# Phase A statistics reworked: strip-wise column sums on the tensor engine, PSUM handed over through ScalarE, and each group's epilogue deferred into the next group

A Trainium2 kernel in raw Bass for eight cores, reviewed for correctness before it was run.

## The reference

~~~python
import numpy as np
import jax
import jax.numpy as jnp
def _softmax(x, axis=-1):
    return jax.nn.softmax(x, axis=axis)
def _gelu(x):
    return jax.nn.gelu(x, approximate=True)
def _silu(x):
    return jax.nn.silu(x)
def _sigmoid(x):
    return jax.nn.sigmoid(x)
def _layernorm(x, axis=-1, eps=1e-5):
    m = jnp.mean(x, axis=axis, keepdims=True)
    v = jnp.var(x, axis=axis, keepdims=True)
    return (x - m) / jnp.sqrt(v + eps)
def _scatter_add(tgt, idx, src, axis=0):
    return tgt.at[idx].add(src)
def _segment_sum(src, seg, n):
    return jax.ops.segment_sum(src, seg, n)
kernel_name = 'mk_sandwich_d1_jaxref_4096_2bb5d5'
def setup_inputs(seed: int = 0):
    np.random.seed(seed)
    _w = jnp.asarray
    def _L0_attn_setup():
        import jax, jax.numpy as jnp
        import numpy as np
        B, S, HID = (1, 2048, 4096)
        H, HK, D = (32, 8, 128)
        L = D // 4
        key = jax.random.key(seed)
        ks = jax.random.split(key, 7)
        s = 0.02
        return {'hidden_states': jax.random.normal(ks[0], (B, S, HID), jnp.float32), 'Wq': jax.random.normal(ks[1], (H * D, HID), jnp.float32) * s, 'Wk_down': jax.random.normal(ks[2], (HK * L, HID), jnp.float32) * s, 'Wv_down': jax.random.normal(ks[3], (HK * L, HID), jnp.float32) * s, 'Wk_up': jax.random.normal(ks[4], (HK * D, HK * L), jnp.float32) * s, 'Wv_up': jax.random.normal(ks[5], (HK * D, HK * L), jnp.float32) * s, 'Wo': jax.random.normal(ks[6], (HID, H * D), jnp.float32) * s}
    _L0_attn_in = _L0_attn_setup()
    def _L0_ffn_setup():
        import jax, jax.numpy as jnp
        import numpy as np
        R = 16
        NUM_EXPERTS = 8
        TOP_K = 2
        LORA_ALPHA = 32
        SCALING = LORA_ALPHA / R
        key = jax.random.key(seed)
        ks = jax.random.split(key, 6)
        d_in, d_out = (4096, 4096)
        x = jax.random.normal(ks[0], (4, 2048, d_in), dtype=jnp.float32)
        W_base = jax.random.normal(ks[1], (d_out, d_in), dtype=jnp.float32) * 0.02
        b_base = jax.random.normal(ks[2], (d_out,), dtype=jnp.float32) * 0.02
        W_router = jax.random.normal(ks[3], (NUM_EXPERTS, d_in), dtype=jnp.float32) * 0.01
        A = jax.random.normal(ks[4], (NUM_EXPERTS, R, d_in), dtype=jnp.float32) * 0.02
        B = jax.random.normal(ks[5], (NUM_EXPERTS, d_out, R), dtype=jnp.float32) * 0.02
        return {'x': x, 'W_base': W_base, 'b_base': b_base, 'W_router': W_router, 'A': A, 'B': B}
    _L0_ffn_in = _L0_ffn_setup()
    _d = {
        "L0_attn_hidden_states": _L0_attn_in["hidden_states"],
        "L0_attn_Wq": _L0_attn_in["Wq"],
        "L0_attn_Wk_down": _L0_attn_in["Wk_down"],
        "L0_attn_Wv_down": _L0_attn_in["Wv_down"],
        "L0_attn_Wk_up": _L0_attn_in["Wk_up"],
        "L0_attn_Wv_up": _L0_attn_in["Wv_up"],
        "L0_attn_Wo": _L0_attn_in["Wo"],
        "L0_ffn_W_base": _L0_ffn_in["W_base"],
        "L0_ffn_b_base": _L0_ffn_in["b_base"],
        "L0_ffn_W_router": _L0_ffn_in["W_router"],
        "L0_ffn_A": _L0_ffn_in["A"],
        "L0_ffn_B": _L0_ffn_in["B"],
    }
    _x0 = _d["L0_attn_hidden_states"]
    _d["L0_attn_hidden_states"] = jax.random.normal(jax.random.fold_in(jax.random.key(seed), 1), (4, 2048, 4096), dtype=_x0.dtype)
    del _x0
    return _d
def reference(L0_attn_hidden_states, L0_attn_Wq, L0_attn_Wk_down, L0_attn_Wv_down, L0_attn_Wk_up, L0_attn_Wv_up, L0_attn_Wo, L0_ffn_W_base, L0_ffn_b_base, L0_ffn_W_router, L0_ffn_A, L0_ffn_B):
    def _L0_attn_ref(hidden_states, Wq, Wk_down, Wv_down, Wk_up, Wv_up, Wo):
        import jax, jax.numpy as jnp
        import numpy as np
        B, S, HID = (1, 2048, 4096)
        H, HK, D = (32, 8, 128)
        L = D // 4
        b, s, _ = hidden_states.shape
        q = (hidden_states @ Wq.T).reshape(b, s, H, D).transpose(0, 2, 1, 3)
        kc = (hidden_states @ Wk_down.T).reshape(b, s, HK, L).transpose(0, 2, 1, 3)
        vc = (hidden_states @ Wv_down.T).reshape(b, s, HK, L).transpose(0, 2, 1, 3)
        lat = jnp.concatenate([kc, vc], axis=-1).reshape(b, s, HK * 2 * L)
        k_cmp, v_cmp = jnp.split(lat, 2, axis=-1)
        k = (k_cmp @ Wk_up.T).reshape(b, s, HK, D).transpose(0, 2, 1, 3)
        v = (v_cmp @ Wv_up.T).reshape(b, s, HK, D).transpose(0, 2, 1, 3)
        n_rep = H // HK
        k = jnp.repeat(k, n_rep, axis=1)
        v = jnp.repeat(v, n_rep, axis=1)
        scale = 1.0 / jnp.sqrt(jnp.asarray(D, hidden_states.dtype))
        scores = jnp.einsum('bhqd,bhkd->bhqk', q, k) * scale
        causal = jnp.tril(jnp.ones((s, s), dtype=bool))
        scores = jnp.where(causal, scores, jnp.asarray(-1000000000.0, scores.dtype))
        attn = jax.nn.softmax(scores, axis=-1)
        out = jnp.einsum('bhqk,bhkd->bhqd', attn, v)
        out = out.transpose(0, 2, 1, 3).reshape(b, s, H * D)
        return out @ Wo.T
    def _L0_ffn_ref(x, W_base, b_base, W_router, A, B):
        import jax, jax.numpy as jnp
        import numpy as np
        R = 16
        NUM_EXPERTS = 8
        TOP_K = 2
        LORA_ALPHA = 32
        SCALING = LORA_ALPHA / R
        orig_shape = x.shape
        d_in = x.shape[-1]
        x_flat = x.reshape(-1, d_in)
        logits = x_flat @ W_router.T
        probs = jax.nn.softmax(logits, axis=-1)
        topk_probs, topk_idx = jax.lax.top_k(probs, TOP_K)
        topk_probs = topk_probs / jnp.sum(topk_probs, axis=-1, keepdims=True)
        onehot = jax.nn.one_hot(topk_idx, NUM_EXPERTS, dtype=x.dtype)
        combine = jnp.einsum('nk,nke->ne', topk_probs, onehot)
        h = jnp.einsum('nd,erd->ner', x_flat, A)
        hw = h * combine[:, :, None]
        expert_out = jnp.einsum('ner,eor->no', hw, B) * SCALING
        base_out = x_flat @ W_base.T + b_base
        out = base_out + expert_out
        return out.reshape(*orig_shape[:-1], W_base.shape[0])
    x = L0_attn_hidden_states
    x = x + _layernorm(_L0_attn_ref(_layernorm(x, axis=-1), L0_attn_Wq, L0_attn_Wk_down, L0_attn_Wv_down, L0_attn_Wk_up, L0_attn_Wv_up, L0_attn_Wo), axis=-1)
    x = x + _layernorm(_L0_ffn_ref(_layernorm(x, axis=-1), L0_ffn_W_base, L0_ffn_b_base, L0_ffn_W_router, L0_ffn_A, L0_ffn_B), axis=-1)
    return x
~~~

## The kernel before

This version passed the check below.

Parts that the change does not touch are left out, as marked.

~~~python
import numpy as np
import ml_dtypes
import concourse.bass as bass
import concourse.mybir as mybir
from concourse.bass_utils import run_bass_kernel_spmd
from contextlib import ExitStack
F32 = mybir.dt.float32
BF16 = mybir.dt.bfloat16
I32 = mybir.dt.int32
AF = mybir.ActivationFunctionType
ALU = mybir.AluOpType
AX = mybir.AxisListType
AP = bass.AP
NPBF = ml_dtypes.bfloat16
D = 4096
S = 2048
HK, H, DH = 8, 32, 128
EPS = 1e-5
ISQ = float(1.0 / np.sqrt(128.0))
NSLOT = 12
KV0, KVS, KVC = 4096, 4112, 37120
class Sem:
    def __init__(self, handle):
        self.h, self.n = handle, 0
class Queue:
    def __init__(self, sem):
        self.sem, self.jobs, self.passed = sem, [], {}
    def _waits(self, tokens):
        need = {}
        for tok in tokens:
            if tok is not None and self.passed.get(tok[0], 0) < tok[1]:
                self.passed[tok[0]] = tok[1]
                need[tok[0]] = tok[1]
        return list(need.items())
    def do(self, fn, *after, tell=True):
        waits = self._waits(after)
        if tell:
            self.sem.n += 1
        self.jobs.append((waits, fn, (self.sem, 1) if tell else None))
        return (self.sem, self.sem.n) if tell else None
    def dma(self, fn, sem, *after):
        waits = self._waits(after)
# ... lines 43 to 45 left out
    def wait(self, *after):
        self.jobs.append((self._waits(after), None, None))
    def emit(self, eng):
        for waits, fn, sig in self.jobs:
            for sem, val in waits:
                eng.wait_ge(sem.h, val)
            if fn is not None:
                ins = fn(eng)
                if sig is not None:
                    ins.then_inc(sig[0].h, sig[1])
def head_units():
    units = []
    for half in range(2):
        for i in range(4 * half + 4):
# ... lines 60 to 62 left out
            if n > 256:
                units.append((half, [(i, 0, q0, n, 0, diag)]))
                units.append((half, [(i, 1, q0, n, 0, diag)]))
            else:
                units.append((half, [(i, 0, q0, n, 0, diag), (i, 1, q0, n, n, diag)]))
    return units
class Program:
    def __init__(self):
        nc = bass.Bass("TRN2", target_bir_lowering=False)
        self.nc = nc
        self.stack = ExitStack()
        ext = lambda n, s, d=F32, k="ExternalInput": nc.dram_tensor(n, s, d, kind=k).ap()
# ... lines 75 to 88 left out
        X, K, W, M = base, base + 65536, base + 139776, base + 188928
        M2, C = M + 16384, M + 20480
        at = lambda n, cols, d, off: nc.alloc_sbuf_tensor_at(n, [128, cols], d, offset=off)
        self.XO = at("XO", 32768, BF16, X)
        self.AU = at("AU", 32768, BF16, X)
        self.FU = at("FU", 32768, BF16, X)
        self.XT = at("XT", 32768, BF16, K)
        self.WKU = at("WKU", 4096, BF16, K)
        self.SQ = at("SQ", 4096, BF16, K + 65536)
        self.KV = at("KV", KVC, BF16, K)
        self.AT = at("AT", 32768, BF16, K)
        self.X3T = at("X3T", 32768, BF16, K)
        self.WRA = at("WRA", 4352, BF16, K + 65536)
        self.RING = at("RING", 2048 * NSLOT, BF16, W)
        self.LAT = at("LAT", 8192, BF16, W + 8 * 4096)
        self.TMP = at("TMP", 2048, F32, M)
        self.QT = at("QT", 3072, BF16, M)
        self.QSQ = at("QSQ", 1024, BF16, M + 6144)
        self.RSTD = at("RSTD", 1024, F32, M + 8192)
        self.MEAN = at("MEAN", 512, F32, M + 12288)
        self.RSO = at("RSO", 512, F32, M + 14336)
        self.ON = at("ON", 1024, BF16, M + 12288)
        self.STG = at("STG", 4096, F32, M)
        self.OUT = at("OUT", 4096, F32, W)
        self.HWT = at("HWT", 1024, BF16, M + 12288)
        self.HWR = at("HWR", 512, BF16, M + 14336)
        self.SML = at("SML", 256, F32, M + 15360)
        self.MSQ = at("MSQ", 512, F32, M2)
        self.PRB = at("PRB", 2048, BF16, M2)
        self.BT = at("BT", 2048, BF16, M2)
        self.SQS = at("SQS", 1024, BF16, M2 + 2048)
        self.ID = at("ID", 128, BF16, C)
        self.MSK = at("MSK", 256, BF16, C + 256)
        self.ONE = at("ONE", 128, BF16, C + 768)
        self.BN = at("BN", 384, F32, C + 1024)
        self.ST = at("ST", 208, F32, C + 2560)
        self.PP = [self.stack.enter_context(nc.psum_tensor(f"ps{i}", [128, 1024], F32)) for i in range(4)]
        sem = lambda n: Sem(self.stack.enter_context(nc.semaphore(n)))
        self.PE, self.ACT, self.DVE, self.POOL, self.SP = (
            Queue(sem(n)) for n in ("s_pe", "s_act", "s_dve", "s_pool", "s_sp"))
        self.ring_sem = [sem(f"s_ring{i}") for i in range(NSLOT)]
        self.x_sem = [sem(f"s_x{i}") for i in range(32)]
        self.wku_sem, self.cst_sem, self.wra_sem = sem("s_wku"), sem("s_cst"), sem("s_wra")
        self.bt_sem = [sem(f"s_bt{i}") for i in range(2)]
        self.xq_sem = [sem(f"s_own{i}") for i in range(4)]
        self.out_sem = [sem(f"s_out{i}") for i in range(7)]
        self.unit = 0
        self.landed = []
        self.free = {b: () for b in range(8)}
    def bk(self, b, off=0, n=512, rows=128):
        return self.PP[b // 2][0:rows, 512 * (b % 2) + off:512 * (b % 2) + off + n]
    def st(self, c, n=1):
        return self.ST[:, c:c + n]
    def next_unit(self, *after):
        n = self.unit
        if n >= 192:
# ... lines 145 to 147 left out
        slot = n % NSLOT
        self.landed.append(self.POOL.dma(
            lambda e: e.dma_start(out=self.RING[:, 2048 * slot:2048 * (slot + 1)], in_=src),
            self.ring_sem[slot], *after))
    def rsqrt_steps(self, v, y, t, n, *after):
        DVE = self.DVE
        V, Y, T = self.st(v, n), self.st(y, n), self.st(t, n)
        a = DVE.do(lambda e: e.tensor_scalar(out=V, in0=V, scalar1=EPS, scalar2=None, op0=ALU.add), *after)
        a = DVE.do(lambda e: e.tensor_scalar(out=Y.bitcast(I32), in0=V.bitcast(I32), scalar1=-0.5,
                                             scalar2=float(0x5F3759DF), op0=ALU.mult, op1=ALU.add), a)
        for _ in range(2):
            a = DVE.do(lambda e: e.tensor_tensor(out=T, in0=Y, in1=Y, op=ALU.mult), a)
            a = DVE.do(lambda e: e.tensor_tensor(out=T, in0=T, in1=V, op=ALU.mult), a)
            a = DVE.do(lambda e: e.tensor_scalar(out=T, in0=T, scalar1=-0.5, scalar2=1.5, op0=ALU.mult, op1=ALU.add), a)
            a = DVE.do(lambda e: e.tensor_tensor(out=Y, in0=Y, in1=T, op=ALU.mult), a)
        return a
    def consts(self):
        SP, DVE = self.SP, self.DVE
        SP.dma(lambda e: e.dma_start(out=self.ID[:], in_=self.id_h[:]), self.cst_sem)
        self.cst = SP.dma(lambda e: e.dma_start(out=self.MSK[:], in_=self.msk_h[:]), self.cst_sem)
        self.ones = DVE.do(lambda e: e.memset(self.ONE[:], 1.0))
        DVE.do(lambda e: e.memset(self.st(0), EPS))
        self.eps = DVE.do(lambda e: e.memset(self.st(1), 1.0))
    def phase_a(self):
        PE, ACT, DVE, POOL = self.PE, self.ACT, self.DVE, self.POOL
        wkv_tok, x_tok, issued = [], {}, []
        def pace():
            return issued[-8] if len(issued) >= 8 else None
        def load_wkv(q):
            wkv_tok.append(POOL.dma(
                lambda e: e.dma_start(out=self.RING[:, 2048 * q:2048 * (q + 1)], in_=self.wkv_h[q]),
                self.ring_sem[q], pace()))
            issued.append(wkv_tok[-1])
        def x_place(s, q):
            t = self.XO if s < 2 else self.XT
            return t, 16384 * (s % 2) + 2048 * q
        def load_x(s, q):
            t, off = x_place(s, q)
            x_tok[s, q] = POOL.dma(lambda e: e.dma_start(out=t[:, off:off + 2048], in_=self.xt_h[8 * s + q]),
                                   self.x_sem[8 * s + q], pace())
            issued.append(x_tok[s, q])
        for q in range(8):
            load_wkv(q)
            load_x(0, q)
        sq_tok, sq_used, kv_tok = {}, {}, {}
        def square(s, q):
            t, off = x_place(s, q)
            n = 8 * s + q
            half = 2048 * (n % 2)
            sq_tok[n] = ACT.do(lambda e: e.activation(out=self.SQ[:, half:half + 2048], in_=t[:, off:off + 2048],
                                                      func=AF.Square), x_tok[s, q], sq_used.get(n - 2))
        def kv_unit(s, q):
            t, off = x_place(s, q)
            order = ([(i, fc) for fc in range(4) for i in range(4)] if q == 0
                     else [(i, fc) for i in range(4) for fc in range(4)])
            for n, (i, fc) in enumerate(order):
                tok = PE.do(lambda e, i=i, fc=fc: e.matmul(
                    out=self.bk(fc), lhsT=self.RING[:, 2048 * q + 512 * i + 128 * fc:2048 * q + 512 * i + 128 * fc + 128],
                    rhs=t[:, off + 512 * i:off + 512 * (i + 1)], start=(q == 0 and i == 0), stop=(q == 7 and i == 3)),
                    wkv_tok[q], x_tok[s, q], *(self.free[fc] if q == 0 and i == 0 else ()), tell=(n == 15))
            kv_tok[s, q] = tok
        def sum_unit(s, q):
            t, off = x_place(s, q)
            b = 4 + 2 * (s % 2)
            for i in range(4):
                PE.do(lambda e, i=i: e.matmul(out=self.bk(b), lhsT=self.ONE[:], rhs=t[:, off + 512 * i:off + 512 * (i + 1)],
                                              start=(q == 0 and i == 0), stop=(q == 7 and i == 3)),
                      self.ones, *(self.free[b] if q == 0 else ()), tell=False)
        def sq_unit(s, q):
            b = 5 + 2 * (s % 2)
            n = 8 * s + q
            half = 2048 * (n % 2)
            for i in range(4):
                tok = PE.do(lambda e, i=i: e.matmul(out=self.bk(b), lhsT=self.ONE[:],
                                                    rhs=self.SQ[:, half + 512 * i:half + 512 * (i + 1)],
                                                    start=(q == 0 and i == 0), stop=(q == 7 and i == 3)),
                            sq_tok[n], *(self.free[b] if q == 0 else ()), tell=(i == 3))
            sq_used[n] = tok
            return tok
        def colsum():
            for fc in range(4):
                for ic in range(32):
                    col = 2048 * (ic // 4) + 512 * (ic % 4) + 128 * fc
                    tok = PE.do(lambda e, fc=fc, ic=ic, col=col: e.matmul(
                        out=self.bk(7, fc, 1), lhsT=self.RING[:, col:col + 128], rhs=self.ONE[:, 0:1],
                        start=(ic == 0), stop=(ic == 31)), tell=(ic == 31))
            self.negcs = DVE.do(lambda e: e.tensor_scalar(out=self.st(4, 4), in0=self.bk(7, 0, 4), scalar1=-1.0,
                                                          scalar2=None, op0=ALU.mult), tok)
            self.free[7] = (self.negcs,)
        lat_done = []
        self.centred = self.mean_used = None
        def group_end(s, st_tok):
            b = 4 + 2 * (s % 2)
            own = s < 2
            rs = self.RSTD[:, 512 * s:512 * (s + 1)] if own else self.RSO[:]
            busy = lat_done[-1] if lat_done else None
            mean = DVE.do(lambda e: e.tensor_scalar(out=self.MEAN[:], in0=self.bk(b), scalar1=1.0 / D, scalar2=None,
                                                    op0=ALU.mult), st_tok, busy, self.centred, self.mean_used)
            tmp = []
            for fc in range(4):
                tmp.append(DVE.do(lambda e, fc=fc: e.scalar_tensor_tensor(
                    out=self.TMP[:, 512 * fc:512 * (fc + 1)], in0=self.MEAN[:], scalar=self.st(4 + fc), in1=self.bk(fc),
                    op0=ALU.mult, op1=ALU.add), mean, self.negcs, busy))
                self.free[fc] = (tmp[-1],)
            msq = DVE.do(lambda e: e.tensor_tensor(out=self.MSQ[:], in0=self.MEAN[:], in1=self.MEAN[:], op=ALU.mult), mean)
            var = DVE.do(lambda e: e.scalar_tensor_tensor(out=rs, in0=self.bk(b + 1), scalar=1.0 / D, in1=self.MSQ[:],
                                                          op0=ALU.mult, op1=ALU.subtract), msq)
            self.free[b], self.free[b + 1] = (mean,), (var,)
            std = ACT.do(lambda e: e.activation(out=rs, in_=rs, func=AF.Sqrt, bias=self.st(0)), var, self.eps)
            rstd = DVE.do(lambda e: e.reciprocal(out=rs, in_=rs), std)
            for fc in range(4):
                for hp in range(2):
                    for jp in range(2):
                        rs_t, rs_off = (self.RSTD, 512 * s) if own else (self.RSO, 0)
                        row = 1024 if own else 512
                        lat = DVE.do(lambda e, fc=fc, hp=hp, jp=jp, rs_t=rs_t, rs_off=rs_off, row=row: e.tensor_tensor(
                            out=AP(self.LAT, 64 * jp * 8192 + (2 * fc + hp) * 1024 + 64 * s, [[8192, 64], [256, 4], [1, 64]]),
                            in0=AP(self.TMP, 64 * hp * 2048 + 512 * fc + jp, [[2048, 64], [2, 4], [8, 64]]),
                            in1=AP(rs_t, 64 * hp * row + rs_off + jp, [[row, 64], [2, 4], [8, 64]]),
                            op=ALU.mult), rstd, tmp[fc])
            lat_done.append(lat)
            if own:
                for k in range(8):
                    off = 16384 * s + 2048 * k
                    self.centred = DVE.do(lambda e, off=off: e.tensor_tensor(
                        out=AP(self.XO, off, [[32768, 128], [512, 4], [1, 512]]),
                        in0=AP(self.XO, off, [[32768, 128], [512, 4], [1, 512]]),
                        in1=AP(self.MEAN, 0, [[512, 128], [0, 4], [1, 512]]), op=ALU.subtract), mean, st_tok, sq_tok[8 * s + 7])
                self.rstd_own = rstd
                self.mean_tok = mean
        def own_means(s):
            b = 4 + 2 * (s % 2)
            for k in range(4):
                tok = PE.do(lambda e, k=k: e.matmul(out=self.bk(b, k, 1), lhsT=self.MEAN[0:1, 128 * k:128 * (k + 1)],
                                                    rhs=self.ST[0:1, 1:2], start=True, stop=True),
                            self.mean_tok, self.eps, *self.free[b], tell=(k == 3))
            self.mean_used = tok
            DVE.do(lambda e: e.tensor_copy(out=self.st(144 + 4 * s, 4), in_=self.bk(b, 0, 4)), tok)
            neg = DVE.do(lambda e: e.tensor_scalar(out=self.st(64 + 4 * s, 4), in0=self.bk(b, 0, 4), scalar1=-1.0,
                                                   scalar2=None, op0=ALU.mult), tok)
            self.free[b] = (neg,)
        for s in range(4):
            if s + 1 < 4:
                for q in range(8):
                    load_x(s + 1, q)
            for q in range(8):
                square(s, q)
                kv_unit(s, q)
                if s == 3:
                    self.next_unit(kv_tok[s, q])
                sum_unit(s, q)
                if q > 0:
                    sq_unit(s, q - 1)
                if q == 1 and s in (1, 2):
                    own_means(s - 1)
            tok = sq_unit(s, 7)
            if s == 0:
                colsum()
            group_end(s, tok)
            if s == 2:
                for k in range(2):
                    self.wku_tok = POOL.dma(lambda e, k=k: e.dma_start(out=self.WKU[:, 2048 * k:2048 * (k + 1)],
                                                                       in_=self.wku_h[k]), self.wku_sem, tok)
        self.lat = lat_done[-1]
    def q_mm(self, h, n, banks):
        half, ic = n // 32, n % 32
        u = 2 * h + ic // 16
        col = 2048 * (u % NSLOT) + 128 * (ic % 16)
        tok = self.PE.do(lambda e: e.matmul(out=self.bk(banks[half]), lhsT=self.RING[:, col:col + 128],
                                            rhs=self.XO[:, 16384 * half + 512 * ic:16384 * half + 512 * (ic + 1)],
                                            start=(ic == 0), stop=(ic == 31)),
                         self.landed[u], self.centred, *(self.free[banks[half]] if ic == 0 else ()),
                         tell=(ic == 31 or n == 47))
        if n in (47, 63):
            if self.unit >= NSLOT:
                self.next_unit(tok)
            else:
                self.owed.append(tok)
        if ic == 31:
            sl = 1024 * (h % 3) + 512 * half
            ev = self.DVE.do(lambda e: e.tensor_tensor(
                out=self.QT[:, sl:sl + 512], in0=self.bk(banks[half]), in1=self.RSTD[:, 512 * half:512 * (half + 1)],
                op=ALU.mult), tok, self.lat, self.rstd_own, self.q_used.get(h - 3))
            self.free[banks[half]] = (ev,)
            self.q_ev[h, half] = ev
    def square(self, src, *after):
        sl = self.qsq_n % 2
        self.qsq_n += 1
        tok = self.ACT.do(lambda e: e.activation(out=self.QSQ[:, 512 * sl:512 * (sl + 1)], in_=src, func=AF.Square),
                          self.qsq_used[sl], self.lat, *after)
        return sl, tok
    def norm(self, sq, b, col):
        sl, sq_tok = sq
        tok = self.PE.do(lambda e: e.matmul(out=self.bk(b), lhsT=self.ONE[:], rhs=self.QSQ[:, 512 * sl:512 * (sl + 1)],
                                            start=True, stop=True), sq_tok, *self.free[b])
        self.qsq_used[sl] = tok
        got = self.DVE.do(lambda e: e.reduce_max(out=self.st(col), in_=self.bk(b), axis=AX.X), tok, self.bound_done)
        self.free[b] = (got,)
        return got
# ... lines 347 to 349 left out
    def bound(self, h, tok):
        q, b = 200 + 2 * (h % 3), 24 + h % 3
        a = self.DVE.do(lambda e: e.scalar_tensor_tensor(out=self.st(28), in0=self.st(q), scalar=self.st(q + 1),
                                                         in1=self.st(20 + (h // 4) % 2), op0=ALU.max, op1=ALU.mult),
                        tok, self.kmax, self.bound_done)
        a = self.DVE.do(lambda e: e.tensor_scalar(out=self.ST[:, 29:30].bitcast(I32), in0=self.ST[:, 28:29].bitcast(I32),
                                                  scalar1=0.5, scalar2=float(0x1FBD1DF5), op0=ALU.mult, op1=ALU.add), a)
        self.bound_tok[h] = self.bound_done = self.DVE.do(lambda e: e.tensor_scalar(
            out=self.st(b), in0=self.st(29), scalar1=-1.05 * ISQ, scalar2=None, op0=ALU.mult), a,
            self.exp_tok.get(20 * (h - 3) + 19))
    def q_src(self, h, half):
        off = 1024 * (h % 3) + 512 * half
# ... lines 362 to 365 left out
    def up(self):
        PE, ACT, DVE = self.PE, self.ACT, self.DVE
        banks = [0, 1, 6, 7]
        count = [0]
        for g in range(8):
            self.v_ones = self.POOL.do(lambda e, g=g: e.memset(
                AP(self.KV, KV0 + KVS * g + 2048 + 128, [[KVC, 128], [129, 16], [1, 1]]), 1.0), self.lat)
        def evict(dst, b, tok):
            q = (ACT, DVE)[count[0] % 2]
            if q is ACT:
                done = ACT.do(lambda e: e.activation(out=dst, in_=b, func=AF.Copy), tok)
            else:
                done = DVE.do(lambda e: e.tensor_copy(out=dst, in_=b), tok)
            return done
        def key_tile(g, pr):
            b = banks[count[0] % 4]
            for jj in range(2):
                tok = PE.do(lambda e, jj=jj: e.matmul(
                    out=self.bk(b), lhsT=self.WKU[:, 1024 * jj + 128 * g:1024 * jj + 128 * (g + 1)],
                    rhs=AP(self.LAT, 2048 * pr + 256 * jj, [[8192, 128], [1024, 2], [1, 256]]),
                    start=(jj == 0), stop=(jj == 1)), self.lat, self.wku_tok, *self.free[b], tell=(jj == 1))
            self.k_tok[g, pr] = evict(self.k_src(g, pr), self.bk(b), tok)
            self.free[b] = (self.k_tok[g, pr],)
            count[0] += 1
        def value_tile(kc, vh):
            b = banks[count[0] % 4]
            i, ab = kc // 2, kc % 2
            for jj in range(2):
                col = 1024 * i + 256 * (2 + jj) + 128 * ab
                tok = PE.do(lambda e, jj=jj, col=col: e.matmul(
                    out=self.bk(b), lhsT=self.LAT[:, col:col + 128],
                    rhs=self.WKU[:, 2048 + 1024 * jj + 512 * vh:2048 + 1024 * jj + 512 * (vh + 1)],
                    start=(jj == 0), stop=(jj == 1)), self.lat, self.wku_tok, *self.free[b], tell=(jj == 1))
            self.v_tok[kc, vh] = evict(AP(self.KV, KV0 + KVS * 4 * vh + 2048 + 129 * kc, [[KVC, 128], [KVS, 4], [1, 128]]),
                                       AP(self.PP[b // 2], 512 * (b % 2), [[1024, 128], [128, 4], [1, 128]]), tok)
            self.free[b] = (self.v_tok[kc, vh],)
            count[0] += 1
# ... lines 403 to 408 left out
        for kc in range(16):
            if kc in pend:
                kind, n, r, sq = pend[kc]
                tok = self.norm(sq, 4 + kc % 2, 200 + 2 * n + r if kind == "q" else 8 + r)
            if 1 <= kc <= 8:
                kind, n, r = rounds[kc - 1]
                pend[kc + 2] = (kind, n, r, self.square(self.q_src(n, r), self.q_ev[n, r]) if kind == "q"
                                else self.square(self.k_src(n, r), self.k_tok[n, r]))
            for vh in range(2):
                end = value_tile(kc, vh)
        self.key_max(0, tok)
        self.bound(0, self.kmax)
        self.bound(1, self.kmax)
        for _ in range(4):
            self.next_unit(end)
        for t in self.owed:
            self.next_unit(t)
        self.owed = []
    PVB = (2, 2, 2, 3, 3, 3, 6, 6)
    PVO = (0, 129, 258, 0, 129, 258, 0, 129)
    def phase_b(self):
        PE, ACT, DVE = self.PE, self.ACT, self.DVE
        self.q_ev, self.q_used, self.bound_tok, self.exp_tok = {}, {}, {}, {}
        self.k_tok, self.v_tok, self.owed = {}, {}, []
        self.qsq_n, self.qsq_used, self.bound_done = 0, [None, None], None
        for h, banks in ((0, (4, 5)), (1, (2, 3))):
            for n in range(64):
                self.q_mm(h, n, banks)
        self.up()
        units = head_units()
        NU = len(units)
        s_tok, mask_tok, pv_tok, on_tok, turned = {}, {}, {}, {}, {}
        at_tok = self.at_tok = {}
        s_free = {0: self.free[0], 1: self.free[1]}
        def scores(J):
            h, u = divmod(J, NU)
            half, pieces = units[u]
            g = h // 4
            kts = list(self.k_tok.values()) + list(self.v_tok.values()) + [self.v_ones] if J == 0 else ()
            for n, (i, ab, q0, cols, off, diag) in enumerate(pieces):
                kt = KV0 + KVS * g + 256 * i + 128 * ab
                tok = PE.do(lambda e, kt=kt, q0=q0, cols=cols, off=off: e.matmul(
                    out=self.bk(J % 2, off, cols), lhsT=self.KV[:, kt:kt + 128],
                    rhs=self.QT[:, 1024 * (h % 3) + q0:1024 * (h % 3) + q0 + cols], start=True, stop=True),
                    self.q_ev[h, half], *kts, *(s_free[J % 2] if J < 2 else (self.exp_tok[J - 2],)), tell=(n == len(pieces) - 1))
            s_tok[J] = tok
            if u == NU - 1:
                self.q_used[h] = tok
        def soft(J):
            h, u = divmod(J, NU)
# ... lines 459 to 461 left out
            self.exp_tok[J] = ACT.do(lambda e: e.activation(
                out=self.PRB[:, pb:pb + tot], in_=self.bk(J % 2, 0, tot), func=AF.Exp, bias=self.st(24 + h % 3), scale=ISQ),
                s_tok[J], self.bound_tok[h], pv_tok.get(J - 4))
            mask_tok[J] = self.exp_tok[J]
            if pieces[0][5]:
                n, ab = pieces[0][3], pieces[0][1]
                if len(pieces) == 1:
                    mask_tok[J] = DVE.do(lambda e: e.tensor_tensor(
                        out=self.PRB[:, pb:pb + 128], in0=self.PRB[:, pb:pb + 128],
                        in1=self.MSK[:, 128 * ab:128 * (ab + 1)], op=ALU.mult), self.exp_tok[J], self.cst)
                else:
                    mask_tok[J] = DVE.do(lambda e: e.tensor_tensor(
                        out=AP(self.PRB, pb, [[2048, 128], [n, 2], [1, 128]]), in0=AP(self.PRB, pb, [[2048, 128], [n, 2], [1, 128]]),
                        in1=AP(self.MSK, 0, [[256, 128], [128, 2], [1, 128]]), op=ALU.mult), self.exp_tok[J], self.cst)
        def values(J):
            h, u = divmod(J, NU)
# ... lines 478 to 481 left out
            for n, (i, ab, blk, off) in enumerate(blocks):
                b = self.PVB[blk]
                first = (u == 0 and blk in (0, 3)) or (u == 6 and blk == 6)
                vt = KV0 + KVS * g + 2048 + 129 * (2 * i + ab)
                tok = PE.do(lambda e, b=b, blk=blk, vt=vt, off=off, first=first, end=(i == blk and ab == 1): e.matmul(
                    out=self.bk(b, self.PVO[blk], 129), lhsT=self.PRB[:, pb + off:pb + off + 128],
                    rhs=self.KV[:, vt:vt + 129], start=first, stop=end, skip_group_check=True),
                    mask_tok[J], *(self.free[b] if first else ()), tell=(n == len(blocks) - 1))
            pv_tok[J] = tok
        def normalise(h, n, tok):
            b, b0, nb = ((2, 0, 3), (3, 3, 3), (6, 6, 2))[n]
            ps, po = self.PP[b // 2], 512 * (b % 2)
            r = DVE.do(lambda e: e.reciprocal(out=self.st(180 + b0, nb), in_=AP(ps, po + 128, [[1024, 128], [129, nb]])),
                       tok, on_tok.get((h - 1, n)))
            on_tok[h, n] = DVE.do(lambda e: e.tensor_tensor(
                out=AP(self.ON, 128 * b0, [[1024, 128], [128, nb], [1, 128]]),
                in0=AP(ps, po, [[1024, 128], [129, nb], [1, 128]]),
                in1=AP(self.ST, 180 + b0, [[208, 128], [1, nb], [0, 128]]), op=ALU.mult), r, turned.get((h - 1, n)))
            self.free[b] = (on_tok[h, n],)
        def turn(h, n):
            b0, nb = ((0, 3), (3, 3), (6, 2))[n]
            for k in range(nb):
                c = 128 * (b0 + k)
                tok = PE.do(lambda e, k=k, c=c: e.matmul(out=self.bk(7, 128 * k, 128), lhsT=self.ON[:, c:c + 128], rhs=self.ID[:],
                                                         start=True, stop=True),
                            on_tok[h, n], self.cst, *self.free[7], tell=(k == nb - 1))
            turned[h, n] = tok
            c = 1024 * h + 128 * b0
# ... lines 510 to 513 left out
        for J in range(32 * NU + 2):
            h, u = divmod(J, NU)
            if h < 32:
                scores(J)
                soft(J)
            if u == 0 and h >= 1:
                normalise(h - 1, 1, pv_tok[J - 3])
            if h < 32:
                if u == 1 and 1 <= h <= 30:
                    sq["q1"] = self.square(self.q_src(h + 1, 1), self.q_ev[h + 1, 1])
                if u == 2 and h >= 1:
                    normalise(h - 1, 2, pv_tok[J - 3])
                    turn(h - 1, 1)
                if u == 4 and h >= 1:
                    turn(h - 1, 2)
                if u == 6 and 1 <= h <= 30:
                    self.bound(h + 1, self.norm(sq["q1"], 7, 200 + 2 * ((h + 1) % 3) + 1))
                if u == 8:
                    normalise(h, 0, pv_tok[J - 3])
                if u == 10:
                    turn(h, 0)
                if u == 11 and h <= 29:
                    sq["q0"] = self.square(self.q_src(h + 2, 0), self.q_ev[h + 2, 0])
                if u == 13 and h <= 29:
                    self.norm(sq["q0"], 7, 200 + 2 * ((h + 2) % 3))
                if h < 28 and h % 4 in (1, 2):
                    g, r = h // 4 + 1, 2 * (h % 4 - 1)
                    if u == 6:
# ... lines 542 to 558 left out
    TB = [4, 5, 0, 1, 2, 3, 6, 7]
    def load_xq(self, k, *after):
        t, c = divmod(k, 4)
        sl = 1024 * (k % 4)
        self.xq_tok[k] = self.SP.dma(lambda e: e.dma_start(out=self.STG[:, sl:sl + 1024],
                                                           in_=self.xq_h[128 * t:128 * (t + 1), 1024 * c:1024 * (c + 1)]),
                                     self.xq_sem[k % 4], *after)
    def dense(self, t, u, og, A, n0, b, *after, tell=False, start, stop):
        n = n0 + 8 * og + u
        off = 2048 * (n % NSLOT)
        def four(e):
            for c in range(4):
                a = 1024 * (4 * u + c) + 128 * t
                ins = e.matmul(out=self.bk(b), lhsT=A[:, a:a + 128], rhs=self.RING[:, off + 512 * c:off + 512 * (c + 1)],
                               start=(start and c == 0), stop=(stop and c == 3))
            return ins
        return self.PE.do(four, self.landed[n], *after, *(self.free[b] if start else ()), tell=tell)
    def phase_c(self):
        PE, ACT, DVE, SP, POOL = self.PE, self.ACT, self.DVE, self.SP, self.POOL
# ... lines 578 to 586 left out
        def evict(t, og, b, tok):
            off = 4096 * t + 512 * og
            ev = ACT.do(lambda e: e.activation(out=self.AU[:, off:off + 512], in_=self.bk(b), func=AF.Copy), tok)
            self.free[b] = (ev,)
            c = 48 * t + 6 * og
            bn[t, og] = DVE.do(lambda e: e.bn_stats(out=self.BN[:, c:c + 6], in_=self.AU[:, off:off + 512]), ev)
        for og in range(7):
            for u in range(8):
                for t in range(8):
                    tok = self.dense(t, u, og, self.AT, 64, self.TB[t], *(self.at_tok[4 * u + 3, n] for n in range(3) if og == 0),
                                     start=(u == 0), stop=(u == 7), tell=(u == 7 or t == 7))
                    if u == 7:
                        evict(t, og, self.TB[t], tok)
                    if t == 7:
                        self.next_unit(tok)
                    if og == 0 and u == 0 and t in (3, 4):
                        self.turn(31, t - 2)
                        if t == 4:
                            self.load_xq(3, self.turned[31, 2])
        self.sqs_end = None
        self.turned_tok, self.x2_ready, self.added = {}, {}, {}
        squared, cen = {}, {}
        def stats(t):
            a = DVE.do(lambda e: e.bn_aggr(out=self.st(32 + 2 * t, 2), in_=self.BN[:, 48 * t:48 * (t + 1)]), bn[t, 7])
            cen[t] = ACT.do(lambda e: e.activation(out=self.st(80 + t), in_=self.st(33 + 2 * t), func=AF.Sqrt, bias=self.st(0)), a)
        def centre(t):
            r = DVE.do(lambda e: e.reciprocal(out=self.st(48 + t), in_=self.st(80 + t)), cen[t])
            m = DVE.do(lambda e: e.tensor_tensor(out=self.st(56 + t), in0=self.st(32 + 2 * t), in1=self.st(48 + t), op=ALU.mult), r)
            c = DVE.do(lambda e: e.tensor_tensor(out=self.st(72 + t), in0=self.st(64 + t), in1=self.st(56 + t), op=ALU.subtract), m)
            cen[t] = DVE.do(lambda e: e.tensor_scalar(
                out=self.AU[:, 4096 * t:4096 * (t + 1)], in0=self.AU[:, 4096 * t:4096 * (t + 1)], scalar1=self.st(48 + t),
                scalar2=self.st(72 + t), op0=ALU.mult, op1=ALU.add), c, bn[t, 7])
        def add(t, k):
            off, n = 4096 * t + 1024 * k, 4 * t + k
            eng = DVE if k < 2 else POOL
# ... lines 622 to 685 left out
    TD = [4, 5, 6, 7, 0, 1, 2, 3]
    def phase_d(self):
        PE, ACT, DVE, SP, POOL = self.PE, self.ACT, self.DVE, self.SP, self.POOL
# ... lines 689 to 699 left out
        def experts(t0, b0):
            L = 32 * t0
# ... lines 702 to 726 left out
        def hw_turn(t0, b):
# ... lines 728 to 731 left out
            self.free[b] = (hwt[t0],)
        def lora_evict(t, og, b=None):
            b = self.TD[t] if b is None else b
            bt = 1024 * (og % 2)
# ... lines 736 to 743 left out
            loraed[og] = ev
        def block(t, u, og, tell=False):
            return self.dense(t, u, og, self.X3T, 128, self.TD[t], *(self.turned_tok[t, f] for f in range(4)),
                              start=(u == 0), stop=False, tell=tell)
# ... lines 748 to 816 left out
        PAIRS = (0, 1, 3)
        def back(t, k):
# ... lines 819 to 826 left out
            return pair, PE.do(eight, *self.free[b], *self.free[b + 1])
        def add(t, k):
            n = 4 * t + k
            off, to = 4096 * t + 1024 * k, stage(n)
# ... lines 831 to 921 left out
~~~

## The change

The change shortens the tensor engine's statistics work in phase A and keeps it from stalling at group boundaries. The sums of x and x² go to four 32-row column strips of one PSUM bank, so that four narrow matmuls can share the array. ScalarE copies the strips and the raw latent projections to SBUF, and one fp32 all-ones matmul per statistic then adds the strips and broadcasts the total. The weight column sums are spread over group 0, and each group's epilogue runs inside the next group, with the last one placed inside head 0's query projection.

~~~diff
--- before.py
+++ after.py
@@ -112,15 +112,16 @@
         self.OUT = at("OUT", 4096, F32, W)
         self.HWT = at("HWT", 1024, BF16, M + 12288)
         self.HWR = at("HWR", 512, BF16, M + 14336)
         self.SML = at("SML", 256, F32, M + 15360)
-        self.MSQ = at("MSQ", 512, F32, M2)
+        self.SUM = at("SUM", 1024, F32, M2)
         self.PRB = at("PRB", 2048, BF16, M2)
         self.BT = at("BT", 2048, BF16, M2)
         self.SQS = at("SQS", 1024, BF16, M2 + 2048)
         self.ID = at("ID", 128, BF16, C)
         self.MSK = at("MSK", 256, BF16, C + 256)
         self.ONE = at("ONE", 128, BF16, C + 768)
+        self.ONF = at("ONF", 128, F32, C + 1024)
         self.BN = at("BN", 384, F32, C + 1024)
         self.ST = at("ST", 208, F32, C + 2560)
         self.PP = [self.stack.enter_context(nc.psum_tensor(f"ps{i}", [128, 1024], F32)) for i in range(4)]
         sem = lambda n: Sem(self.stack.enter_context(nc.semaphore(n)))
@@ -165,8 +166,9 @@
         SP, DVE = self.SP, self.DVE
         SP.dma(lambda e: e.dma_start(out=self.ID[:], in_=self.id_h[:]), self.cst_sem)
         self.cst = SP.dma(lambda e: e.dma_start(out=self.MSK[:], in_=self.msk_h[:]), self.cst_sem)
         self.ones = DVE.do(lambda e: e.memset(self.ONE[:], 1.0))
+        self.ones_f = DVE.do(lambda e: e.memset(self.ONF[:], 1.0))
         DVE.do(lambda e: e.memset(self.st(0), EPS))
         self.eps = DVE.do(lambda e: e.memset(self.st(1), 1.0))
     def phase_a(self):
         PE, ACT, DVE, POOL = self.PE, self.ACT, self.DVE, self.POOL
@@ -205,55 +207,79 @@
                     out=self.bk(fc), lhsT=self.RING[:, 2048 * q + 512 * i + 128 * fc:2048 * q + 512 * i + 128 * fc + 128],
                     rhs=t[:, off + 512 * i:off + 512 * (i + 1)], start=(q == 0 and i == 0), stop=(q == 7 and i == 3)),
                     wkv_tok[q], x_tok[s, q], *(self.free[fc] if q == 0 and i == 0 else ()), tell=(n == 15))
             kv_tok[s, q] = tok
+        def strip(b, i):
+            return self.PP[b // 2][32 * i:32 * i + 32, 512 * (b % 2):512 * (b % 2) + 512]
         def sum_unit(s, q):
             t, off = x_place(s, q)
             b = 4 + 2 * (s % 2)
             for i in range(4):
-                PE.do(lambda e, i=i: e.matmul(out=self.bk(b), lhsT=self.ONE[:], rhs=t[:, off + 512 * i:off + 512 * (i + 1)],
-                                              start=(q == 0 and i == 0), stop=(q == 7 and i == 3)),
-                      self.ones, *(self.free[b] if q == 0 else ()), tell=False)
+                tok = PE.do(lambda e, i=i: e.matmul(out=strip(b, i), lhsT=self.ONE[:, 0:32],
+                                                    rhs=t[:, off + 512 * i:off + 512 * (i + 1)], start=(q == 0), stop=(q == 7)),
+                            self.ones, *(self.free[b] if q == 0 else ()), tell=(i == 3 and q == 7))
+            return tok
         def sq_unit(s, q):
             b = 5 + 2 * (s % 2)
             n = 8 * s + q
             half = 2048 * (n % 2)
             for i in range(4):
-                tok = PE.do(lambda e, i=i: e.matmul(out=self.bk(b), lhsT=self.ONE[:],
+                tok = PE.do(lambda e, i=i: e.matmul(out=strip(b, i), lhsT=self.ONE[:, 0:32],
                                                     rhs=self.SQ[:, half + 512 * i:half + 512 * (i + 1)],
-                                                    start=(q == 0 and i == 0), stop=(q == 7 and i == 3)),
+                                                    start=(q == 0), stop=(q == 7)),
                             sq_tok[n], *(self.free[b] if q == 0 else ()), tell=(i == 3))
             sq_used[n] = tok
             return tok
-        def colsum():
+        def colsum(q):
             for fc in range(4):
-                for ic in range(32):
-                    col = 2048 * (ic // 4) + 512 * (ic % 4) + 128 * fc
-                    tok = PE.do(lambda e, fc=fc, ic=ic, col=col: e.matmul(
+                for i in range(4):
+                    col = 2048 * q + 512 * i + 128 * fc
+                    tok = PE.do(lambda e, fc=fc, i=i, col=col: e.matmul(
                         out=self.bk(7, fc, 1), lhsT=self.RING[:, col:col + 128], rhs=self.ONE[:, 0:1],
-                        start=(ic == 0), stop=(ic == 31)), tell=(ic == 31))
-            self.negcs = DVE.do(lambda e: e.tensor_scalar(out=self.st(4, 4), in0=self.bk(7, 0, 4), scalar1=-1.0,
-                                                          scalar2=None, op0=ALU.mult), tok)
-            self.free[7] = (self.negcs,)
+                        start=(q == 0 and fc == 0 and i == 0), stop=(q == 7 and i == 3), skip_group_check=True),
+                        self.ones, tell=(q == 7 and fc == 3 and i == 3))
+            if q == 7:
+                self.negcs = DVE.do(lambda e: e.tensor_scalar(out=self.st(4, 4), in0=self.bk(7, 0, 4), scalar1=-1.0,
+                                                              scalar2=None, op0=ALU.mult), tok)
+                self.free[7] = (self.negcs,)
         lat_done = []
         self.centred = self.mean_used = None
-        def group_end(s, st_tok):
+        raw, summed, spread = {}, {}, {}
+        def hand_over(s, sum_tok, sq_tok_):
+            b = 4 + 2 * (s % 2)
+            used = spread.get(s - 1)
+            for k, tok in ((0, sum_tok), (1, sq_tok_)):
+                summed[s, k] = ACT.do(lambda e, k=k: e.activation(out=self.SUM[:, 512 * k:512 * (k + 1)], in_=self.bk(b + k),
+                                                                  func=AF.Copy), tok, used)
+                if k == 0:
+                    for fc in range(4):
+                        raw[s, fc] = ACT.do(lambda e, fc=fc: e.activation(out=self.TMP[:, 512 * fc:512 * (fc + 1)], in_=self.bk(fc),
+                                                                          func=AF.Copy), kv_tok[s, 7], lat_done[-1] if lat_done else None)
+                        self.free[fc] = (raw[s, fc],)
+        def spread_sums(s):
+            b = 4 + 2 * (s % 2)
+            for k in range(2):
+                tok = PE.do(lambda e, k=k: e.matmul(out=self.bk(b + k), lhsT=self.ONF[:], rhs=self.SUM[:, 512 * k:512 * (k + 1)],
+                                                    start=True, stop=True), summed[s, k], self.ones_f, tell=(k == 1))
+            spread[s] = tok
+        def group_end(s):
             b = 4 + 2 * (s % 2)
             own = s < 2
             rs = self.RSTD[:, 512 * s:512 * (s + 1)] if own else self.RSO[:]
             busy = lat_done[-1] if lat_done else None
-            mean = DVE.do(lambda e: e.tensor_scalar(out=self.MEAN[:], in0=self.bk(b), scalar1=1.0 / D, scalar2=None,
-                                                    op0=ALU.mult), st_tok, busy, self.centred, self.mean_used)
+            mean = DVE.do(lambda e: e.tensor_scalar(out=self.MEAN[:], in0=self.bk(b), scalar1=1.0 / (32 * D), scalar2=None,
+                                                    op0=ALU.mult), spread[s], busy, self.centred, self.mean_used)
+            msq = DVE.do(lambda e: e.tensor_tensor(out=rs, in0=self.MEAN[:], in1=self.MEAN[:], op=ALU.mult), mean)
+            var = DVE.do(lambda e: e.scalar_tensor_tensor(out=rs, in0=self.bk(b + 1), scalar=1.0 / (32 * D), in1=rs,
+                                                          op0=ALU.mult, op1=ALU.subtract), msq)
+            self.free[b], self.free[b + 1] = (mean,), (var,)
             tmp = []
             for fc in range(4):
                 tmp.append(DVE.do(lambda e, fc=fc: e.scalar_tensor_tensor(
-                    out=self.TMP[:, 512 * fc:512 * (fc + 1)], in0=self.MEAN[:], scalar=self.st(4 + fc), in1=self.bk(fc),
-                    op0=ALU.mult, op1=ALU.add), mean, self.negcs, busy))
-                self.free[fc] = (tmp[-1],)
-            msq = DVE.do(lambda e: e.tensor_tensor(out=self.MSQ[:], in0=self.MEAN[:], in1=self.MEAN[:], op=ALU.mult), mean)
-            var = DVE.do(lambda e: e.scalar_tensor_tensor(out=rs, in0=self.bk(b + 1), scalar=1.0 / D, in1=self.MSQ[:],
-                                                          op0=ALU.mult, op1=ALU.subtract), msq)
-            self.free[b], self.free[b + 1] = (mean,), (var,)
+                    out=self.TMP[:, 512 * fc:512 * (fc + 1)], in0=self.MEAN[:], scalar=self.st(4 + fc),
+                    in1=self.TMP[:, 512 * fc:512 * (fc + 1)], op0=ALU.mult, op1=ALU.add), mean, self.negcs, raw[s, fc]))
+            return own, rs, mean, var, tmp
+        def group_out(s, own, rs, mean, var, tmp):
             std = ACT.do(lambda e: e.activation(out=rs, in_=rs, func=AF.Sqrt, bias=self.st(0)), var, self.eps)
             rstd = DVE.do(lambda e: e.reciprocal(out=rs, in_=rs), std)
             for fc in range(4):
                 for hp in range(2):
@@ -271,9 +297,9 @@
                     off = 16384 * s + 2048 * k
                     self.centred = DVE.do(lambda e, off=off: e.tensor_tensor(
                         out=AP(self.XO, off, [[32768, 128], [512, 4], [1, 512]]),
                         in0=AP(self.XO, off, [[32768, 128], [512, 4], [1, 512]]),
-                        in1=AP(self.MEAN, 0, [[512, 128], [0, 4], [1, 512]]), op=ALU.subtract), mean, st_tok, sq_tok[8 * s + 7])
+                        in1=AP(self.MEAN, 0, [[512, 128], [0, 4], [1, 512]]), op=ALU.subtract), mean, spread[s], sq_tok[8 * s + 7])
                 self.rstd_own = rstd
                 self.mean_tok = mean
         def own_means(s):
             b = 4 + 2 * (s % 2)
@@ -294,22 +320,31 @@
                 square(s, q)
                 kv_unit(s, q)
                 if s == 3:
                     self.next_unit(kv_tok[s, q])
-                sum_unit(s, q)
+                if s == 0:
+                    colsum(q)
+                if q == 0 and s > 0:
+                    spread_sums(s - 1)
+                    ended = group_end(s - 1)
+                if q == 2 and s > 0:
+                    group_out(s - 1, *ended)
+                sum_end = sum_unit(s, q)
                 if q > 0:
                     sq_unit(s, q - 1)
-                if q == 1 and s in (1, 2):
+                if q == 6 and s in (1, 2):
                     own_means(s - 1)
             tok = sq_unit(s, 7)
-            if s == 0:
-                colsum()
-            group_end(s, tok)
+            hand_over(s, sum_end, tok)
             if s == 2:
                 for k in range(2):
                     self.wku_tok = POOL.dma(lambda e, k=k: e.dma_start(out=self.WKU[:, 2048 * k:2048 * (k + 1)],
                                                                        in_=self.wku_h[k]), self.wku_sem, tok)
-        self.lat = lat_done[-1]
+        def last_group():
+            spread_sums(3)
+            group_out(3, *group_end(3))
+            self.lat = lat_done[-1]
+        self.last_group = last_group
     def q_mm(self, h, n, banks):
         half, ic = n // 32, n % 32
         u = 2 * h + ic // 16
         col = 2048 * (u % NSLOT) + 128 * (ic % 16)
@@ -433,8 +468,10 @@
         self.qsq_n, self.qsq_used, self.bound_done = 0, [None, None], None
         for h, banks in ((0, (4, 5)), (1, (2, 3))):
             for n in range(64):
                 self.q_mm(h, n, banks)
+                if h == 0 and n == 16:
+                    self.last_group()
         self.up()
         units = head_units()
         NU = len(units)
         s_tok, mask_tok, pv_tok, on_tok, turned = {}, {}, {}, {}, {}
~~~

## The check

The check is the build for the chip, then a run in the instruction-level simulator with its race detector on. The run must end, and the outputs must be finite and agree with the reference within bounds. The ways it can end:

A. it passes
B. a data race: two accesses to the same memory (SBUF, PSUM or DRAM) that nothing orders, a PSUM bank conflict among them
C. a semaphore race: a wait that different increments can meet, or an increment or clear that is not ordered with a wait and can change what the wait sees
D. deadlock or hang: instructions wait on each other for ever, whether the build finds the cycle, the simulator stops, or the run times out
E. NaN or inf turns up in an output or on the way
F. wrong values: finite, but they differ from the reference by more than the check allows
G. a read of memory that was never written or still holds another tile's data, or an access out of bounds
H. the build refuses the kernel: no space, an operand or instruction that the hardware rules do not allow, or a check of the builder such as low-precision accumulation
I. the chip stops the program with an error

## The review, before the run

**Strip accumulation (most doubtful).** `strip(b, i)` writes partitions 32i to 32i+31 with `lhsT=self.ONE[:, 0:32]`, `start=(q == 0)`, `stop=(q == 7)`. Four groups are therefore open in one bank, one per quadrant. The Trainium skill's PSUM page says a `first_mm` clears the bank only on the quadrants it writes, so strip 1's start leaves strip 0's bits alone. Each strip gets eight matmuls, and the four strips cover all 128 rows, so the later full-height copy reads nothing unwritten.

Two questions remain. One is whether an output starting at partition 96 is accepted with no explicit tile position. The other is whether the group check separates quadrants, since `skip_group_check` is absent here. The skill's TensorE page lists 0/32/64/96 as legal output starts.

**Scaling.** Every row of a strip holds the same partial sum, so the `ONF` matmul yields 32 times the total. `1.0 / (32 * D)` appears in both `mean` and `var`. Both operands are fp32 and N=512 fills exactly one bank.

**Column sums.** `colsum(q)` interleaves four columns of bank 7 with a single start at q=0, fc=0, i=0. The other columns find clear bits and overwrite, as the existing `values` code does. Bank 7 is idle in group 0, which uses banks 4 and 5. `sq_unit(1, 0)` waits on `self.free[7]`, which is `negcs`. The ring slots are already waited for by `kv_unit`.

**SUM.** ACT writes it after `spread.get(s - 1)`, and PE reads it after `summed[s, k]`. It takes 4096 bytes from M2 and ends exactly at C. `PRB` reuses it only behind later PE score tokens.

**ONF over BN.** They share bytes from C+1024. PE's last read is `spread_sums(3)`. DVE waits on `spread[3]` in `group_end(3)`, long before phase C's `bn_stats`.

**TMP.** `raw[s, fc]` waits on `kv_tok[s, 7]` and `lat_done[-1]`. At that point `group_out(s-1)` has been traced at q=2, so the token is the previous group's latent. The in-place DVE update waits on `raw[s, fc]`. `QT` overwrites TMP only after `self.lat`.

**Banks 0–3.** `self.free[fc] = (raw[s, fc],)` is set before `kv_unit(s+1, 0)` reads it. `q_mm` for head 1 and `up` inherit the same tokens.

**Banks 4–7.** `spread_sums(s)` rewrites b and b+1 after ACT's copies of each, while group s+1 uses the other pair. `own_means(0)` at s=1, q=6 uses bank 4 before `sum_unit(2, 0)` waits on `neg`. `own_means(1)` uses bank 6 likewise. In phase B, `spread_sums(3)` uses 6 and 7 while head 0 uses 4 and 5.

**MEAN and rs.** `mean` waits on `busy`, `self.centred` and `self.mean_used`. `own_means(s-1)` at q=6 follows `group_out` at q=2, which sets `mean_tok`, and precedes the next `group_end`. Using `rs` as scratch for the squared mean is safe because `mean` already waited for the last latent that read `RSO`.

**XO centring.** It waits on `spread[s]`, which follows every PE read of that group, and on `sq_tok[8 * s + 7]` for ACT's reads.

**Deadlock.** ACT's hand-over of group s waits for PE's `sq_unit(s, 7)` and for latents whose Sqrt stands earlier in ACT's queue. PE's `kv_unit(s+1, 0)` waits only on that hand-over. DVE waits on the spread and the Sqrt. No cycle appears.

**Tokens.** `sum_unit` tells only at q=7, i=3, and that last return is `sum_end`. `spread` tells at k=1, which covers both statistics. `colsum` tells once. No wait takes a missing count.

**self.lat.** It is now set at n=16 of head 0. Its first use is the eviction at n=31, and `up` comes later. `WKU` still waits for `sq_unit(2, 7)`, and the `KV` ones wait on a latent that follows every XT and SQ read.

**Numerics.** The sums stay fp32; the E[x²]−mean² form is unchanged.

The place that deserves the least trust is the strip at partition 96 together with the group check.

Chances: A 77%, B 3%, C 1%, D 2%, E 1%, F 4%, G 1%, H 10%, I 1%.

Forecast: A

## The result

The version passed the check. It also gave the right result on a Trainium2 chip.

## Why

The build, the simulator with its race detector, and a Trainium2 run all accepted this version. No ablation is shown, so the reasons below come from reading the code, and every slip named below is not run.

**Two start rules, each fitting its layout.** The strips use `start=(q == 0)` for every `i`, because each strip lies in its own 32-partition quadrant and needs its own clear. Keeping the old `start=(q == 0 and i == 0)` would have left strips 1 to 3 adding onto whatever their written-bits allowed.

`colsum(q)` needs the opposite rule. Its four columns of bank 7 share all quadrants and are now interleaved, with q outside fc. It starts only at `q == 0 and fc == 0 and i == 0`, and the other columns find clear bits and overwrite. The old rule, one start per fc, was sound when each column ran its 32 steps to the end. With the new nesting, fc=1's start would clear column 0's bits after four of its 32 steps, and q=1 would overwrite that partial sum.

**Scale.** A strip's 32 rows are equal, and `ONF` sums all 128 rows. The result is 32 times the total, and `1.0 / (32 * D)` removes that factor in both `mean` and `var`. Changing only one of the two would have given wrong statistics; with the mean alone 32 times too large, the variance could also turn negative ahead of the Sqrt.

**Bank reuse.** `spread_sums` overwrites banks b and b+1 without reading `self.free`. What protects it is `summed[s, k]`: each matmul waits for the ScalarE copy that read the very bank it overwrites. That same token covers the write of its half of `SUM`. In the other direction, `used = spread.get(s - 1)` keeps ScalarE from refilling `SUM` early.

**TMP across the deferral.** `hand_over(s)` picks up `lat_done[-1]` when it is traced. `group_out(s - 1)` was traced at q=2 of the same trip, so the token is that of group s-1's last read of TMP. Had `group_out` been placed after `hand_over`, the token would have been one group old, and ScalarE could have overwritten TMP before VectorE's reads.

**MEAN and own_means.** `own_means` moved to q=6, after `group_out` at q=2 sets `self.mean_tok`. At s=1, no printed line sets it earlier. `self.mean_used` is then set before the next `group_end` waits on it.

**Last group.** `last_group` runs after n=16 of head 0. `self.lat` is first used by the eviction at n=31, which also overwrites TMP through `QT`. `spread_sums(3)` uses banks 6 and 7, while head 0 uses 4 and 5. Placing it after n=31 would have left that eviction with no `self.lat` from this phase.

**No cycle.** In code order, `hand_over(s-1)` comes first. The next trip follows with `kv_unit(s, 0)`, `spread_sums(s-1)`, `group_end(s-1)`, `group_out(s-1)` and `hand_over(s)`. The Sqrt of `group_out(s-1)` stands in ScalarE's queue ahead of the copies that wait for its latent. Each of these cross-engine waits points to something earlier in this order.

**Shared bytes.** `SUM` is 4096 bytes and ends at C. `ONF` covers C+1024 to C+1536, inside `BN`, whose first printed write comes in phase C. By then VectorE has waited on `spread[3]`.

The evidence does not settle whether every wait is needed, how large the numerical margin is, or whether the change saves time.

## On a chip

A simulator pass leaves open whether silicon keeps four start flags in one bank apart when the narrow matmuls overlap. The Trainium skill's PSUM page says groups in different quadrants of one bank are independent and that different column tiles may use one bank at once. The chip run here gave the right result, but nothing shown says how far those matmuls overlapped.

## The review in hindsight

The forecast was right. The deciding step was the strip analysis: "a `first_mm` clears the bank only on the quadrants it writes, so strip 1's start leaves strip 0's bits alone". Together with the factor of 32, it answered the main numerical question about the sums of x and x². Evaluating `lat_done[-1]` at its place in the trace closed the TMP hazard, and placing the Sqrt ahead of the waiting copies in ScalarE's queue closed the deadlock question.

The doubt about an output at partition 96 and about the group check was fair, since no printed line answered it. The successful build and run did.

One sentence is too strong: "PE's `kv_unit(s+1, 0)` waits only on that hand-over". The matmul also takes `wkv_tok[q]` and `x_tok[s, q]`. Those are loads paced by earlier loads, so the conclusion stands. The column-sum line was correct, but did not say that the new loop order is what made the single start necessary.

## What to carry to other kernels

When a change reorders or splits PSUM accumulation, recheck every start flag against the bank and quadrants it clears: unless the region is memset to 0 and no matmul has a start (the PSUM page's other idiom, trn2 only), groups whose matmuls each write only their own quadrant, with no wider start to clear it, each need their own, while interleaved groups on disjoint columns of the same quadrants take the start on the first matmul issued there and on no later one. When an epilogue is deferred, look up which token each "latest" variable holds at the new place in the trace, and confirm that scratch contents, banks and attributes last until the late reader. When an all-ones matmul sums replicated rows, carry the replication count into every scale that uses the result.
